# A change to a kernel

A Trainium2 kernel in Tile for eight cores. Each change is traced through the code before it is run; then its result is given, and at the end why.

## The inputs

From the reference program:

~~~python
kernel_name = 'mk_macaron_d1_jaxref_r8_c31123'
_drawn_inputs = setup_float32
def setup_float32(seed: int=0):
    np.random.seed(seed)
    _w = jnp.asarray
    def _L0_attn_setup():
        import jax, jax.numpy as jnp
        import numpy as np
        HIDDEN = 128
        HEADS = 16
        HEAD_DIM = HIDDEN // HEADS
        key = jax.random.key(0)
        ks = jax.random.split(key, 9)
        s = 1.0 / np.sqrt(HIDDEN)
        def lin(kw, kb):
            W = jax.random.uniform(kw, (HIDDEN, HIDDEN), jnp.float32, -s, s)
            b = jax.random.uniform(kb, (HIDDEN,), jnp.float32, -s, s)
            return (W, b)
        Wq, bq = lin(ks[0], ks[1])
        Wk, bk = lin(ks[2], ks[3])
        Wv, bv = lin(ks[4], ks[5])
        Wo, bo = lin(ks[6], ks[7])
        x = jax.random.normal(ks[8], (2, 256, HIDDEN), jnp.float32)
        return {'x': x, 'Wq': Wq, 'bq': bq, 'Wk': Wk, 'bk': bk, 'Wv': Wv, 'bv': bv, 'Wo': Wo, 'bo': bo}
    _L0_attn_in = _L0_attn_setup()
    def _L0_ffn_setup():
        import jax, jax.numpy as jnp
        import numpy as np
        K = 2
        key = jax.random.key(0)
        ks = jax.random.split(key, 7)
        B, S, D, E = (2, 256, 128, 8)
        H = 4 * D
        sd = 1.0 / np.sqrt(D)
        sh = 1.0 / np.sqrt(H)
        return {'x': jax.random.normal(ks[0], (B, S, D), jnp.float32), 'Wr': jax.random.normal(ks[1], (D, E), jnp.float32) * sd, 'br': jax.random.normal(ks[2], (E,), jnp.float32) * sd, 'W1': jax.random.normal(ks[3], (E, D, H), jnp.float32) * sd, 'b1': jax.random.normal(ks[4], (E, H), jnp.float32) * sd, 'W2': jax.random.normal(ks[5], (E, H, D), jnp.float32) * sh, 'b2': jax.random.normal(ks[6], (E, D), jnp.float32) * sh}
    _L0_ffn_in = _L0_ffn_setup()
    _d = {'L0_attn_x': _L0_attn_in['x'], 'L0_attn_Wq': _L0_attn_in['Wq'], 'L0_attn_bq': _L0_attn_in['bq'], 'L0_attn_Wk': _L0_attn_in['Wk'], 'L0_attn_bk': _L0_attn_in['bk'], 'L0_attn_Wv': _L0_attn_in['Wv'], 'L0_attn_bv': _L0_attn_in['bv'], 'L0_attn_Wo': _L0_attn_in['Wo'], 'L0_attn_bo': _L0_attn_in['bo'], 'L0_ffn_Wr': _L0_ffn_in['Wr'], 'L0_ffn_br': _L0_ffn_in['br'], 'L0_ffn_W1': _L0_ffn_in['W1'], 'L0_ffn_b1': _L0_ffn_in['b1'], 'L0_ffn_W2': _L0_ffn_in['W2'], 'L0_ffn_b2': _L0_ffn_in['b2']}
    _x0 = _d['L0_attn_x']
    _d['L0_attn_x'] = jax.random.normal(jax.random.fold_in(jax.random.key(0), 1), (8, 512, 128), dtype=_x0.dtype)
    del _x0
    return _d
def setup_float32(seed=0):
    import zlib
    import numpy as np
    out = dict(_drawn_inputs(seed))
    spreads = {}
    factors = {'L0_attn_Wq': 2.751, 'L0_attn_bq': 8.0, 'L0_attn_Wk': 2.67, 'L0_attn_bk': 8.0}
    for name, (base, spread) in spreads.items():
        noise = np.random.default_rng([zlib.crc32(name.encode()), seed]).standard_normal(out[name].shape)
        drawn = base * np.exp(spread * noise) if base else spread * noise
        out[name] = jnp.asarray(drawn.astype(out[name].dtype))
    for name, factor in factors.items():
        out[name] = (out[name] * factor).astype(out[name].dtype)
    return out
def setup_inputs():
    return {k: jnp.asarray(v).astype(jnp.bfloat16) for k, v in setup_float32(0).items()}
~~~

## The kernel

This version passes the check below.

~~~python
import numpy as np
from concourse import mybir, bass
F32 = mybir.dt.float32
BF = mybir.dt.bfloat16
I32 = mybir.dt.int32
ACTF = mybir.ActivationFunctionType
OP = mybir.AluOpType
AX = mybir.AxisListType
ET = mybir.EngineType
P = 128
E = 8
S = 512
SCALE = float(1.0 / np.sqrt(8))
BOUND = 60.0
def input_shard_spec():
    return {"L0_attn_x": (("core_a", "core_b", "hbm"), None, None)}
def run(*gens):
    live = [[g, n] for g, n in gens]
    while live:
        for it in list(live):
            for _ in range(it[1]):
                try:
                    next(it[0])
                except StopIteration:
                    live.remove(it)
                    break
def kernel(tc, ins, outs):
    nc = tc.nc
    out = outs[0]
    g = lambda n: ins["L0_" + n]
    nc.scalar.preload_act_table_set("natural_log_exp_and_others")
    with (
        tc.sbuf_pool(name="const", bufs=1) as cp,
        tc.sbuf_pool(name="big", bufs=1) as bp,
        tc.sbuf_pool(name="work", bufs=2) as wp,
    ):
        BANKS = {"S": 1, "up": 4, "ph": 2, "acc": 1, "po": 1}
        phase = {}
        def ps(tag, shape, dt=F32, name=None):
            return phase["pool"].tile(list(shape), dt, name=name or tag, tag=tag, bufs=BANKS[tag])
        xs = bp.tile([P, 4, P], BF, name="xs")
        nc.sync.dma_start(out=xs[:], in_=g("attn_x")[0].rearrange("(p c) d -> p c d", c=4))
        ident = cp.tile([P, P], BF, name="ident")
        identf = cp.tile([P, P], F32, name="identf")
        warm = cp.tile([P, 512], BF, name="warm")
        b1p = cp.tile([P, 512], BF, name="b1p")
        b2p = cp.tile([P, P], BF, name="b2p")
        brow = cp.tile([P, P], BF, name="brow")
        onesb = cp.tile([P, P], BF, name="onesb")
        eps = cp.tile([P, 1], F32, name="eps")
        nc.vector.memset(ident[:], 1.0)
        nc.vector.memset(warm[:], 0.0)
        nc.gpsimd.affine_select(out=ident[:], in_=ident[:], pattern=[[-1, P]], compare_op=OP.is_equal,
                                fill=0.0, base=0, channel_multiplier=1)
        nc.vector.memset(b1p[:], 0.0)
        nc.vector.memset(eps[:], 1e-5)
        nc.vector.memset(b2p[:], 0.0)
        nc.vector.memset(brow[:], 0.0)
        nc.vector.memset(onesb[:], 1.0)
        wr = cp.tile([P, E], BF, name="wr")
        brb = cp.tile([P, E], BF, name="brb")
        w1 = bp.tile([P, E, 512], BF, name="w1")
        w2 = bp.tile([P, E, 4, P], BF, name="w2")
        w1v = g("ffn_W1").rearrange("e d h -> d e h")
        w2v = g("ffn_W2").rearrange("e (p c) d -> p e c d", c=4)
        nc.scalar.dma_start(out=b1p[0:8], in_=g("ffn_b1")[:, :])
        nc.scalar.dma_start(out=wr[:], in_=g("ffn_Wr")[:, :])
        nc.scalar.dma_start(out=brb[:], in_=g("ffn_br")[:].partition_broadcast(P))
        for i in range(4):
            nc.sync.dma_start(out=w1[:, 2 * i:2 * i + 2], in_=w1v[:, 2 * i:2 * i + 2])
        for i in range(4):
            nc.sync.dma_start(out=w2[:, 2 * i:2 * i + 2], in_=w2v[:, 2 * i:2 * i + 2])
            if i == 0:
                nc.sync.dma_start(out=b2p[0:8], in_=g("ffn_b2")[:, :])
        wqkvo = bp.tile([P, 4, P], BF, name="wqkvo")
        bvb = cp.tile([P, P], BF, name="bvb")
        bob = cp.tile([P, P], BF, name="bob")
        for i, n in enumerate(["Wq", "Wk", "Wv", "Wo"]):
            nc.sync.dma_start(out=wqkvo[:, i], in_=g("attn_" + n)[:, :])
        nc.sync.dma_start(out=brow[0:1], in_=g("attn_bq")[:].rearrange("(o p) -> o p", o=1))
        nc.sync.dma_start(out=brow[1:2], in_=g("attn_bk")[:].rearrange("(o p) -> o p", o=1))
        nc.sync.dma_start(out=bvb[:], in_=g("attn_bv")[:].partition_broadcast(P))
        nc.sync.dma_start(out=bob[:], in_=g("attn_bo")[:].partition_broadcast(P))
        sel = cp.tile([P, E, P], BF, name="sel")
        nc.gpsimd.tensor_copy(sel[:], ident[:, 0:E].unsqueeze(2).to_broadcast([P, E, P]))
        cent = cp.tile([P, P], BF, name="cent")
        nc.vector.tensor_scalar(cent[:], ident[:], -1.0 / P, None, OP.add)
        b1s = cp.tile([P, 512], BF, name="b1s")
        nc.vector.tensor_scalar(b1s[:], b1p[:], 1.0 / P, None, OP.mult)
        wgp = cp.tile([P, 8, P], BF, name="wgp")
        nc.gpsimd.memset(wgp[:, 0:4], 0.0)
        nc.gpsimd.tensor_copy(identf[:], ident[:])
        vaug = bp.tile([P, 4, 16, 9], BF, name="vaug")
        oslow = bp.tile([P, 4, P], BF, name="oslow")
        x1 = bp.tile([P, 4, P], F32, name="x1")
        x1b = bp.tile([P, 4, P], F32, name="x1b")
        x2 = bp.tile([P, 4, P], F32, name="x2")
        kT = bp.tile([P, S], BF, name="kT")
        qc = bp.tile([P, S], BF, name="qc")
        qT = bp.tile([P, 4, S], BF, name="qT")
        fin = bp.tile([P, 4, P], BF, name="fin")
        wrf = cp.tile([P, E], F32, name="wrf")
        cw = cp.tile([P, E], F32, name="cw")
        bT = cp.tile([P, 2], F32, name="bT")
        wT = bp.tile([P, 4, P], BF, name="wT")
        w1c = bp.tile([P, E, 512], BF, name="w1c")
        mx = cp.tile([P, 4], F32, name="mx")
        flag = cp.tile([P, 1], I32, name="flag")
        def prep_w1(e):
            pc = ps("up", (P, 512), F32, "pc")
            nc.tensor.matmul(pc[:], sel[:, e], b1s[:], start=True, stop=False)
            nc.tensor.matmul(pc[:], cent[:], w1[:, e], start=False, stop=True)
            nc.scalar.copy(w1c[:, e].rearrange("p (c i) -> p c i", c=4), pc[:].rearrange("p (i c) -> p c i", c=4))
        def ln_stats(src, n):
            st = wp.tile([P, n, 6], F32, name=f"st{n}")
            mv = wp.tile([P, n, 2], F32, name=f"mv{n}")
            for c in range(n):
                nc.vector.bn_stats(st[:, c], src[:, c])
            for c in range(n):
                nc.vector.bn_aggr(mv[:, c], st[:, c])
            lv = wp.tile([P, n], F32, name=f"lv{n}")
            nc.scalar.activation(lv[:], mv[:, :, 1], ACTF.Ln, bias=eps[:])
            rs = wp.tile([P, n], F32, name=f"rs{n}")
            nc.scalar.activation(rs[:], lv[:], ACTF.Exp, scale=-0.5)
            nm = wp.tile([P, n], F32, name=f"nm{n}")
            nc.vector.scalar_tensor_tensor(nm[:], mv[:, :, 0], -1.0, rs[:], OP.mult, OP.mult)
            return rs, nm
        def normalized_T(src, n, rs, nm, plus, name):
            xn = wp.tile([P, n, P], BF, name=f"xn{n}")
            for c in range(n):
                nc.vector.tensor_scalar(xn[:, c], src[:, c], rs[:, c:c + 1], nm[:, c:c + 1], OP.mult, OP.add)
            pt = ps("ph", (P, n * P), BF, "pt")
            for c in range(n):
                nc.tensor.transpose(pt[:, c * P:(c + 1) * P], xn[:, c], ident[:])
            xT = wp.tile([P, n * P], BF, name=name + str(n))
            if plus:
                nc.vector.tensor_scalar(xT[:], pt[:], plus, None, OP.add)
            else:
                nc.vector.tensor_copy(xT[:], pt[:])
            return xT
        def router(src, n, c0, rs, nm, f32, res):
            dt = F32 if f32 else BF
            pt = ps("ph", (P, n * P), dt, "ptr")
            for c in range(n):
                nc.tensor.transpose(pt[:, c * P:(c + 1) * P], src[:, c], (identf if f32 else ident)[:])
            xT = wp.tile([P, n * P], dt, name=f"xT{n}{f32}")
            nc.scalar.copy(xT[:], pt[:])
            yield
            pr = ps("ph", (P, n, E), F32, "pr")
            for c in range(n):
                nc.tensor.matmul(pr[:, c], xT[:, c * P:(c + 1) * P], (wrf if f32 else wr)[:], start=True, stop=True)
            bc = [P, n, E]
            t = wp.tile(bc, F32, name=f"t{n}")
            nc.gpsimd.tensor_tensor(t[:], cw[:].unsqueeze(1).to_broadcast(bc), nm[:].unsqueeze(2).to_broadcast(bc), OP.mult)
            nc.gpsimd.tensor_tensor(t[:], t[:], brb[:].unsqueeze(1).to_broadcast(bc), OP.add)
            sc = wp.tile(bc, F32, name=f"sc{n}")
            nc.vector.tensor_tensor(sc[:], pr[:], rs[:].unsqueeze(2).to_broadcast(bc), OP.mult)
            nc.vector.tensor_tensor(sc[:], sc[:], t[:], OP.add)
            m8 = wp.tile([P, n, 8], F32, name=f"m8{n}")
            for c in range(n):
                nc.vector.max(m8[:, c], sc[:, c])
            ex = wp.tile(bc, F32, name=f"ex{n}")
            nc.vector.tensor_tensor(ex[:], sc[:], m8[:, :, 0:1].to_broadcast(bc), OP.subtract)
            nc.scalar.activation(ex[:], ex[:], ACTF.Exp)
            pe = wp.tile(bc, F32, name=f"pe{n}")
            nc.vector.tensor_tensor(pe[:], sc[:], m8[:, :, 1:2].to_broadcast(bc), OP.is_ge)
            nc.vector.tensor_tensor(pe[:], pe[:], ex[:], OP.mult)
            sm = wp.tile([P, n], F32, name=f"sm{n}")
            nc.vector.tensor_reduce(out=sm[:], in_=pe[:], axis=AX.X, op=OP.add)
            nc.vector.reciprocal(sm[:], sm[:])
            wg = wgp[:, (4 if f32 else 0) + c0:(4 if f32 else 0) + c0 + n]
            nc.vector.scalar_tensor_tensor(wg[:, :, 0:E], pe[:], 0.5, sm[:].unsqueeze(2).to_broadcast(bc), OP.mult, OP.mult)
            yield
            pw = ps("ph", (P, n * P), BF, "pw")
            for c in range(n):
                nc.tensor.transpose(pw[:, c * P:(c + 1) * P], wg[:, c], ident[:])
            nc.scalar.copy(res[:], pw[:])
            yield
        def ffn(xo, wgT, n, src, dst, act, phtag="ph", late=()):
            N = n * P
            kk = 512 // N
            hts = {}
            wb = wp.tile([P, E, N], BF, name=f"wb{n}")
            box = {}
            def weights():
                m = 512 // N
                box["acc"] = acc = ps("acc", (P, n, P), F32)
                for c in range(n):
                    nc.tensor.matmul(acc[:, c], wgT[:, c * P:(c + 1) * P], b2p[:], start=(c == 0), stop=False,
                                     skip_group_check=True)
                for e0 in range(0, E, m):
                    pb = ps(phtag, (P, m, N), F32, "pb")
                    for i in range(m):
                        nc.tensor.matmul(pb[:, i], sel[:, e0 + i], wgT[:], start=True, stop=True)
                    i = 0
                    while i < m:
                        k = i
                        while k < m and ((e0 + k) in act) == ((e0 + i) in act):
                            k += 1
                        d = wb[:, e0 + i:e0 + k]
                        if (e0 + i) in act:
                            nc.vector.tensor_tensor(d, pb[:, i:k], xo[:].unsqueeze(1).to_broadcast([P, k - i, N]), OP.mult)
                        else:
                            nc.scalar.copy(d, pb[:, i:k])
                        i = k
                    yield
            def up(e):
                hts[e] = hT = wp.tile([P, 4, N], BF, name=f"hT{n}", bufs=4)
                rhs = wb[:, e] if e in act else xo[:]
                for k0 in range(0, 4, kk):
                    ph = ps(phtag, (P, kk, N), F32, "ph")
                    for k in range(kk):
                        nc.tensor.matmul(ph[:, k], w1c[:, e, (k0 + k) * P:(k0 + k + 1) * P], rhs, start=True, stop=True)
                    d = hT[:, k0:k0 + kk]
                    if e in act or e in late:
                        nc.scalar.activation(d, ph[:], ACTF.Relu)
                    else:
                        nc.vector.scalar_tensor_tensor(d, ph[:], 0.0, wb[:, e].unsqueeze(1).to_broadcast([P, kk, N]),
                                                       OP.max, OP.mult)
                    yield
            def down(e):
                acc = box["acc"]
                for k in range(4):
                    for c in range(n):
                        nc.tensor.matmul(acc[:, c], hts[e][:, k, c * P:(c + 1) * P], w2[:, e, k],
                                         start=False, stop=(k == 3 and e == E - 1), skip_group_check=True)
            if not late:
                yield from weights()
            for e in range(E):
                yield from up(e)
                if late and e == late[-1]:
                    yield from weights()
                    for l in late:
                        nc.vector.tensor_tensor(hts[l][:], hts[l][:], wb[:, l].unsqueeze(1).to_broadcast([P, 4, N]), OP.mult)
                        if l != e:
                            down(l)
                elif e and e - 1 not in late[:-1]:
                    down(e - 1)
                    yield
            down(E - 1)
            nc.vector.tensor_tensor(dst, box["acc"][:], src, OP.add)
            yield
        def head(src, n, c0, f32, res):
            rs, nm = ln_stats(src, n)
            yield
            res["xo"] = normalized_T(src, n, rs, nm, 1.0, f"xo{f32}")
            yield
            res["wgT"] = wp.tile([P, n * P], BF, name=f"wgT{n}{f32}")
            yield from router(src, n, c0, rs, nm, f32, res["wgT"])
        def drain(gen):
            for _ in gen:
                pass
        def qkv(h):
            cs = slice(2 * h, 2 * h + 2)
            ts = slice(h * 256, (h + 1) * 256)
            src = x1[:, cs]
            rs, nm = ln_stats(src, 2)
            nc.gpsimd.tensor_tensor(x1b[:, cs], src, bob[:].unsqueeze(1).to_broadcast([P, 2, P]), OP.add)
            yield
            anT = normalized_T(src, 2, rs, nm, 0.0, "anT")
            yield
            pq = ps("ph", (P, 2, 256), F32, "pq")
            nc.tensor.matmul(pq[:, 0], wT[:, 0], anT[:], start=True, stop=True)
            nc.tensor.matmul(pq[:, 1], wT[:, 1], anT[:], start=True, stop=True)
            nc.scalar.activation(qc[:, ts], pq[:, 0], ACTF.Identity, bias=bT[:, 0:1])
            nc.vector.tensor_scalar(kT[:, ts], pq[:, 1], bT[:, 1:2], None, OP.add)
            for j in range(4):
                nc.vector.tensor_scalar(qT[:, j, ts], qc[:, ts], maskj[:, j:j + 1], None, OP.mult)
            yield
            pv = ps("ph", (P, 2, P), F32, "pv")
            for c in range(2):
                nc.tensor.matmul(pv[:, c], anT[:, c * P:(c + 1) * P], wT[:, 2], start=True, stop=True)
            nc.vector.tensor_tensor(vaug[:, cs, :, 0:8], pv[:].rearrange("p c (h d) -> p c h d", d=8),
                                    bvb[:].rearrange("p (h d) -> p h d", d=8).unsqueeze(1).to_broadcast([P, 2, 16, 8]), OP.add)
            sq = wp.tile([P, 2, 256], BF, name="sq")
            nc.gpsimd.tensor_tensor(sq[:, 0], qc[:, ts], qc[:, ts], OP.mult)
            nc.gpsimd.tensor_tensor(sq[:, 1], kT[:, ts], kT[:, ts], OP.mult)
            yield
            pn = ps("ph", (P, 2, 256), F32, "pn")
            nc.tensor.matmul(pn[:], hblk[:].rearrange("p h d -> p (h d)"), sq[:], start=True, stop=True)
            nc.vector.tensor_reduce(out=mx[:, 2 * h:2 * h + 2], in_=pn[:], axis=AX.X, op=OP.max)
            yield
        def check():
            m2 = wp.tile([P, 2], F32, name="m2")
            nc.vector.tensor_tensor(m2[:], mx[:, 0:2], mx[:, 2:4], OP.max)
            okb = wp.tile([P, 1], BF, name="okb")
            nc.vector.tensor_tensor(m2[:, 0:1], m2[:, 0:1], m2[:, 1:2], OP.mult)
            nc.vector.tensor_scalar(okb[:], m2[:, 0:1], BOUND * BOUND * 8.0, None, OP.is_le)
            pf = ps("ph", (P, 1), F32, "pf")
            nc.tensor.matmul(pf[:], onesb[:], okb[:], start=True, stop=True)
            nc.vector.tensor_scalar(flag[:], pf[:], 127.5, None, OP.is_lt)
        class Attn:
            def __init__(self, c0, n):
                self.c0, self.n, self.po, self.pend, self.first = c0, n, None, None, True
            def scores(self, kc, js):
                n = self.n
                sp = ps("S", (P, 4, len(js), n * P), F32, "sp")
                for jj, j in enumerate(js):
                    for gi in range(4):
                        nc.tensor.matmul(sp[:, gi, jj], kT[32 * gi:32 * gi + 32, kc * P:(kc + 1) * P],
                                         qT[32 * gi:32 * gi + 32, j, self.c0 * P:(self.c0 + n) * P],
                                         start=True, stop=True)
                pT = wp.tile([P, 4, len(js), n * P], BF, name=f"pT{n}", bufs=4)
                for gi in range(4):
                    nc.scalar.activation(pT[:, gi], sp[:, gi], ACTF.Exp, scale=SCALE)
                return kc, js, pT
            def values(self, kc, js, pT):
                if self.po is None:
                    self.po = ps("po", (P, self.n, 16, 9), F32)
                for gi in range(4):
                    for jj, j in enumerate(js):
                        h = 4 * gi + j
                        for c in range(self.n):
                            nc.tensor.matmul(self.po[:, c, h], pT[:, gi, jj, c * P:(c + 1) * P], vaug[:, kc, h],
                                             start=self.first, stop=(kc == 3), skip_group_check=True)
                            self.first = False
            def steps(self, kcs, last=False):
                m = 4 // self.n
                for kc in kcs:
                    for j0 in range(0, 4, m):
                        u = self.scores(kc, list(range(j0, j0 + m)))
                        if self.pend is not None:
                            self.values(*self.pend)
                        self.pend = u
                        yield
                if last:
                    self.values(*self.pend)
                    yield
            def project(self):
                n, po = self.n, self.po
                cs = slice(self.c0, self.c0 + n)
                ri = wp.tile([P, n, 16], F32, name=f"ri{n}")
                nc.vector.reciprocal(ri[:], po[:, :, :, 8])
                on = wp.tile([P, n, P], BF, name=f"on{n}")
                nc.vector.tensor_tensor(on[:].rearrange("p c (h d) -> p c h d", d=8), po[:, :, :, 0:8],
                                        ri[:].unsqueeze(3).to_broadcast([P, n, 16, 8]), OP.mult)
                nc.vector.copy_predicated(on[:], flag[:].unsqueeze(2).to_broadcast([P, n, P]), oslow[:, cs])
                pt = ps("ph", (P, n * P), BF, "pto")
                for c in range(n):
                    nc.tensor.transpose(pt[:, c * P:(c + 1) * P], on[:, c], ident[:])
                oT = wp.tile([P, n * P], BF, name=f"oT{n}")
                nc.vector.tensor_copy(oT[:], pt[:])
                yield
                pa = ps("ph", (P, n, P), F32, "pa")
                for c in range(n):
                    nc.tensor.matmul(pa[:, c], oT[:, c * P:(c + 1) * P], wT[:, 3], start=True, stop=True)
                nc.vector.tensor_tensor(x2[:, cs], pa[:], x1b[:, cs], OP.add)
                yield
        def exact_attention():
            with tc.For_i(0, 4, 1) as c:
                with tc.For_i(0, 16, 1) as h:
                    qh = wp.tile([P, P], BF, name="qh")
                    nc.vector.tensor_scalar(qh[:], qc[:, bass.ds(c * P, P)], hsel[:, bass.ds(h, 1)], None, OP.mult)
                    vh = wp.tile([P, 4, 8], BF, name="vh")
                    nc.vector.tensor_copy(vh[:], vaug[:, :, bass.ds(h, 1), 0:8].rearrange("p k o d -> p k (o d)"))
                    sp = ps("ph", (P, S), F32, "sps")
                    nc.tensor.matmul(sp[:], qh[:], kT[:], start=True, stop=True)
                    m = wp.tile([P, 1], F32, name="m")
                    nc.vector.tensor_reduce(out=m[:], in_=sp[:], axis=AX.X, op=OP.max)
                    nc.vector.tensor_scalar(m[:], m[:], -SCALE, None, OP.mult)
                    pr = wp.tile([P, S], BF, name="prs")
                    rsum = wp.tile([P, 1], F32, name="rsum")
                    nc.scalar.activation(pr[:], sp[:], ACTF.Exp, scale=SCALE, bias=m[:], accum_out=rsum[:])
                    pt = ps("ph", (P, S), BF, "pts")
                    for kc in range(4):
                        nc.tensor.transpose(pt[:, kc * P:(kc + 1) * P], pr[:, kc * P:(kc + 1) * P], ident[:])
                    pT = wp.tile([P, S], BF, name="pTs")
                    nc.vector.tensor_copy(pT[:], pt[:])
                    po = ps("ph", (P, 8), F32, "pos")
                    for kc in range(4):
                        nc.tensor.matmul(po[:], pT[:, kc * P:(kc + 1) * P], vh[:, kc], start=(kc == 0), stop=(kc == 3))
                    nc.vector.reciprocal(rsum[:], rsum[:])
                    nc.vector.tensor_scalar(oslow[:].rearrange("p c d -> p (c d)")[:, bass.ds(c * P + h * 8, 8)], po[:],
                                            rsum[:], None, OP.mult)
        A, B = {}, {}
        maskj = cp.tile([P, 4], F32, name="maskj")
        hsel = cp.tile([P, 16], F32, name="hsel")
        hblk = cp.tile([P, 16, 8], BF, name="hblk")
        with tc.psum_pool(name="ps1", bufs=1, reuse_waits="tile") as phase["pool"]:
            pwarm = ps("acc", (P, 512), F32, "pwarm")
            for _ in range(9):
                nc.tensor.matmul(pwarm[:], warm[:, :P], warm[:], start=True, stop=True)
            hA, hB = head(xs[:, 0:2], 2, 0, False, A), head(xs[:, 2:4], 2, 2, False, B)
            next(hA)
            pcw = ps("po", (P, E), F32, "pcw")
            nc.tensor.matmul(pcw[:], onesb[:], wr[:], start=True, stop=True)
            nc.scalar.copy(cw[:], pcw[:])
            prep_w1(0)
            prep_w1(1)
            next(hA)
            drain(hA)
            prep_w1(2)
            prep_w1(3)
            fA = ffn(A["xo"], A["wgT"], 2, xs[:, 0:2], x1[:, 0:2], (3, 5, 7), "up", (0, 1))
            for _ in range(4):
                next(fA)
            def rest_of_prologue():
                for e in range(4, 8):
                    prep_w1(e)
                    yield
                nc.gpsimd.memset(wgp[:, 4:8], 0.0)
                nc.gpsimd.memset(vaug[:], 1.0)
                nc.gpsimd.memset(oslow[:], 0.0)
                nc.gpsimd.tensor_copy(wrf[:], wr[:])
                nc.vector.tensor_reduce(out=maskj[:], in_=ident[:].rearrange("p (g j d) -> p j g d", g=4, j=4),
                                        axis=AX.XY, op=OP.add)
                nc.vector.tensor_reduce(out=hsel[:], in_=ident[:].rearrange("p (h d) -> p h d", d=8), axis=AX.X, op=OP.add)
                nc.gpsimd.tensor_copy(hblk[:], hsel[:].unsqueeze(2).to_broadcast([P, 16, 8]))
                yield
                pb1 = ps("ph", (P, P), BF, "pb1")
                nc.tensor.transpose(pb1[:], brow[:], ident[:])
                nc.vector.tensor_copy(bT[:], pb1[:, 0:2])
                yield
                ptw = ps("ph", (P, 512), BF, "ptw")
                for i in range(4):
                    nc.tensor.transpose(ptw[:, i * P:(i + 1) * P], wqkvo[:, i], ident[:])
                nc.scalar.copy(wT[:].rearrange("p i o -> p (i o)"), ptw[:])
                yield
            run((fA, 1), (rest_of_prologue(), 1), (hB, 1))
        with tc.psum_pool(name="ps2", bufs=1, reuse_waits="tile") as phase["pool"]:
            a0, a1, a2 = Attn(0, 2), Attn(2, 1), Attn(3, 1)
            fB = ffn(B["xo"], B["wgT"], 2, xs[:, 2:4], x1[:, 2:4], (2, 5))
            run((qkv(0), 1), (fB, 2))
            a0s = a0.steps([0, 1])
            for _ in range(2):
                next(a0s)
                for _ in range(5):
                    next(fB, None)
            drain(fB)
            run((qkv(1), 1), (a0s, 1))
            check()
            run((a0.steps([2], False), 1))
            val = nc.values_load(flag[0:1, 0:1], engines=[ET.PE, ET.Activation, ET.DVE, ET.Pool, ET.SP], min_val=0, max_val=1)
            with tc.If(val != 0):
                exact_attention()
            run((a0.steps([3], True), 1))
            C, D, F = {}, {}, {}
            a1s, a2s = a1.steps([0, 1, 2, 3], True), a2.steps([0, 1, 2, 3], True)
            def block(a, c0, n, res, act):
                yield from a.project()
                yield from head(x2[:, c0:c0 + n], n, c0, True, res)
                yield from ffn(res["xo"], res["wgT"], n, x2[:, c0:c0 + n], fin[:, c0:c0 + n], act)
            f0 = block(a0, 0, 2, C, (3, 6))
            run((a1s, 1), (f0, 3))
            f1 = block(a1, 2, 1, D, (1, 4, 6))
            run((a2s, 1), (f1, 1), (f0, 3))
            f2 = block(a2, 3, 1, F, (1, 3, 5, 7))
            run((f2, 1), (f1, 1), (f0, 1))
        ov = out[:, :, :].rearrange("r (p c) d -> p r c d", c=4)
        for h, (lo, hi) in enumerate(((0, 3), (3, 4))):
            recv = bp.tile([P, E, hi - lo, P], BF, name=f"recv{h}")
            with tc.collective(replica_groups=[list(range(8))], shared_outs=[recv[:]], sems=1) as cc:
                (rsem,) = cc.sems
                cc.remote_dma_broadcast_einops(recv[:], fin[:, lo:hi], remote_sem=rsem, repeat="R p c d -> S p R c d")
                cc.wait_inc(rsem, 16, acquire=[recv[:]])
            nc.sync.dma_start(out=ov[:, :, lo:hi], in_=recv[:])
~~~

## The check

Each version is built for the chip and then run in the instruction-level simulator with its race detector on. The run must end, and the outputs must be finite and agree with the reference within bounds. A version can fail by a data race, a semaphore race, a deadlock, NaN or inf, wrong values, a read of memory that it has not written, or a refusal by the build. The simulator fills memory that was never written with NaN and refuses most reads of bytes that still belong to an earlier tile. Tile gives a tile its slot at its first write; tiles of one tag take their slots in the order in which the code first writes them, while other ready work may be reordered; a deadlock over slots is found when the kernel is built. The race detector takes semaphore waits and drains, with what follows from them, as order. Queue order serves between TensorE's matmuls and transposes, except in the row-tile case below; on another engine it does not order a compute instruction's write after an earlier compute instruction's read, whatever the distance. It also counts as data races, when nothing orders them, two engines on one PSUM bank and 32-partition quadrant, reads included; two matmuls from different row tiles of one tiling mode into one bank and quadrant; and two Pool instructions in which different Q7 cores both read or both write the same 16 partitions, the cores being counted from each operand's start partition. A wait on an engine's compute instruction covers its earlier compute instructions. Most reads of SBUF or PSUM bytes last written under another tensor's name are refused, padding included.

## Change 1, to the kernel above

~~~diff
--- before.py
+++ after.py
@@ -14,16 +14,16 @@
 BOUND = 60.0
 def input_shard_spec():
     return {"L0_attn_x": (("core_a", "core_b", "hbm"), None, None)}
-def run(*gens):
-    live = [[g, n] for g, n in gens]
-    while live:
-        for it in list(live):
-            for _ in range(it[1]):
-                try:
-                    next(it[0])
-                except StopIteration:
-                    live.remove(it)
-                    break
+def run(first, *others):
+    while True:
+        for _ in range(first[1]):
+            try:
+                next(first[0])
+            except StopIteration:
+                return
+        for gen, n in others:
+            for _ in range(n):
+                next(gen, None)
 def kernel(tc, ins, outs):
     nc = tc.nc
     out = outs[0]
@@ -416,7 +416,10 @@
                     nc.tensor.transpose(ptw[:, i * P:(i + 1) * P], wqkvo[:, i], ident[:])
                 nc.scalar.copy(wT[:].rearrange("p i o -> p (i o)"), ptw[:])
                 yield
-            run((fA, 1), (rest_of_prologue(), 1), (hB, 1))
+            rp = rest_of_prologue()
+            run((fA, 1), (rp, 1), (hB, 1))
+            drain(rp)
+            drain(hB)
         with tc.psum_pool(name="ps2", bufs=1, reuse_waits="tile") as phase["pool"]:
             a0, a1, a2 = Attn(0, 2), Attn(2, 1), Attn(3, 1)
             fB = ffn(B["xo"], B["wgT"], 2, xs[:, 2:4], x1[:, 2:4], (2, 5))
@@ -428,6 +431,7 @@
                     next(fB, None)
             drain(fB)
             run((qkv(1), 1), (a0s, 1))
+            drain(a0s)
             check()
             run((a0.steps([2], False), 1))
             val = nc.values_load(flag[0:1, 0:1], engines=[ET.PE, ET.Activation, ET.DVE, ET.Pool, ET.SP], min_val=0, max_val=1)
@@ -436,16 +440,23 @@
             run((a0.steps([3], True), 1))
             C, D, F = {}, {}, {}
             a1s, a2s = a1.steps([0, 1, 2, 3], True), a2.steps([0, 1, 2, 3], True)
-            def block(a, c0, n, res, act):
+            def chain(a, c0, n, res):
                 yield from a.project()
                 yield from head(x2[:, c0:c0 + n], n, c0, True, res)
+            def second(c0, n, res, act):
                 yield from ffn(res["xo"], res["wgT"], n, x2[:, c0:c0 + n], fin[:, c0:c0 + n], act)
-            f0 = block(a0, 0, 2, C, (3, 6))
-            run((a1s, 1), (f0, 3))
-            f1 = block(a1, 2, 1, D, (1, 4, 6))
-            run((a2s, 1), (f1, 1), (f0, 3))
-            f2 = block(a2, 3, 1, F, (1, 3, 5, 7))
-            run((f2, 1), (f1, 1), (f0, 1))
+            ch0, ch1, ch2 = chain(a0, 0, 2, C), chain(a1, 2, 1, D), chain(a2, 3, 1, F)
+            def filler():
+                yield from ch0
+                yield from second(0, 2, C, (3, 6))
+                yield from ch1
+                yield from second(2, 1, D, (1, 4, 6))
+            fill = filler()
+            run((a1s, 1), (fill, 3))
+            run((a2s, 1), (ch1, 1), (fill, 3))
+            run((ch2, 1), (fill, 2))
+            drain(fill)
+            drain(second(3, 1, F, (1, 3, 5, 7)))
         ov = out[:, :, :].rearrange("r (p c) d -> p r c d", c=4)
         for h, (lo, hi) in enumerate(((0, 3), (3, 4))):
             recv = bp.tile([P, E, hi - lo, P], BF, name=f"recv{h}")
~~~

### Trace

1. The diff, in order.
 - `run` becomes `run(first, *others)`: it stops when `first` is exhausted, and the others are stepped with `next(gen, None)`.
 - End of pool ps1: `rp` and `hB` are drained after `run`.
 - `run((qkv(0), 1), (fB, 2))` is textually unchanged but now stops with `qkv(0)`. `drain(a0s)` is added.
 - `block` splits into `chain` (project, head) and `second` (ffn). `filler` strings ch0, second, ch1, second together. The schedule of the three attention parts changes. Tags touched: PSUM "po", "acc", "ph", "S"; work tags of n=1 and n=2. No shape or bufs count changes.

2. Prologue. `fA` is stepped four times first: kk = 512//256 = 2, so up(0) and up(1) give two yields each. Remaining: weights 4, e=2..7 three each (18), final 1, which is 23. `rp` has 4+1+1+1 = 7 yields and `hB` has 1+1+3 = 5. In 23 rounds both end, and the drains add nothing. Does up(4) precede prep_w1(4)? up(4) starts at fA step 11 (4+3+3+1), and prep_w1(4) is traced in round 1, prep_w1(7) in round 4. Each round also steps in the old order, so this section emits the old sequence.

3. Is work lost because `run` returns on StopIteration? The final statements of `ffn`, `qkv`, `steps`, `project` and `router` all precede a last `yield`, so a generator that has given its last yield has emitted everything. `qkv(0)` has five yields: five full rounds, and the sixth `next` returns. fB then stands at 10 of 28 (weights 4, up0 2, seven times 3, final 1).

4. The loop `for _ in range(2): next(a0s)` with five `next(fB, None)` now really interleaves: fB goes to 15 and 20, then `drain(fB)` emits the last 8, ending in the write of `x1[:, 2:4]`. Question: does a0s read anything not written? `a0.steps([0, 1])` reads `kT` columns 0..255, `qT[:, j, 0:256]` and `vaug[:, 0:2]`. `qkv(0)` writes `kT[:, ts]` and `qT[:, j, ts]` with ts = 0..255, and `vaug[:, cs, :, 0:8]` with cs = 0..2; the ninth column comes from `memset(vaug[:], 1.0)` in rp. `qkv(1)` reads `x1[:, 2:4]`, and its `ln_stats` starts after `drain(fB)`. All sources come first in the code.

5. PSUM during that overlap. ps2 holds S at 4·2·256·4 = 8192 B, four banks, plus ph 2, acc 1, po 1: eight banks. fB's open accumulation lives in "acc" while a0's lives in "po". The Trainium skill's PSUM page says a `first_mm` clears bits over the whole bank in the quadrants written, so two open groups that each start with `first_mm` in one bank and quadrant would lose sums; here the groups stand in separate tiles, each rounded up to a bank. The four row tiles in `scores` write `sp[:, gi, jj]`, 2·256·4 = 2048 B per gi, one bank each; for n=1, 4·128·4 is again 2048. No bank is shared between row tiles.

6. Can "ph" with two slots form a cycle under the new order? Every ph tile is taken, filled and read between two yields: `pt` then copy in `normalized_T`; `ptr` then `nc.scalar.copy(xT[:], pt[:])` before the yield; `pr` then the `sc` multiply; `pw` then copy; `pb` then its `d` writes; `ph` then Relu or max. No generator suspends while an unread ph tile remains, so no interleaving can strand one.

7. `run((qkv(1), 1), (a0s, 1))`: a0s has 4 yields (m = 2, two kcs), two already used, so both others come in rounds 1 and 2; `drain(a0s)` is empty. `pend` for kc=1 stays and is consumed by the first trip of `a0.steps([2])`. `check()` follows both `mx` halves. At the `If`, fB is finished and the live items are a0's po and one pending pT2 (four bufs), the same as before the change.

8. First overlap of the tail: `run((a1s, 1), (fill, 3))`. a1s has n=1, m=4: four steps plus one for `last`, five rounds. Round 1: a1 scores only; fill runs both halves of `a0.project` and ln. Round 2: a1 calls `values`, taking "po". The lone po slot needs a0.po's last reader, `po[:, :, :, 0:8]` in project, and that is traced in round 1. fill receives 15 steps: ch0's 7 (2+1+1+3), then 8 of second. `second` evaluates `res["xo"]` only when first stepped, after ch0 has set both keys.

9. Could fill reach ch1 too soon, before a1 has all its values? At 15 steps it is inside second(0), step 8 of 28. a1s is complete when this run returns. Next, `run((a2s, 1), (ch1, 1), (fill, 3))`: round 1 scores for a2, then ch1's first step reads a1.po; round 2 a2's `values` takes po after that reader. Order holds for the second handover as well. After five rounds ch1 stands at 5 of 7, its `xT1True` made and not yet read, and second(0) at 23 of 28.

10. `run((ch2, 1), (fill, 2))`: a2s ended with its `last` values, so `a2.project` has whole sums. Seven rounds give fill 14 steps: second(0) 24..28, ch1 6 and 7, then seven of second(2). ch1 is stepped by hand earlier and by `yield from` later, never while already executing, and a partly used generator continues where it stopped. At step 28 fin[:, 0:2] is written and acc read out.

11. "acc" has one slot. C's acc is taken in weights and read by the last `tensor_tensor` of second(0); D's is taken only after, in second(2); F's after `drain(fill)`. Strictly serial, so no earlier acc waits on a later one.

12. Work tags with two bufs where D and F overlap: xn1, xoTrue1, wgT1True, rs1, nm1, xT1True, sc1, m81 and the like see exactly two tiles, one from ch1 and one from ch2. So D's `xo` and `wgT` remain while F's are made. wb1 is D then F. The hT1 tag has four bufs; `down(e-1)` follows up(e), so the fifth finds the first read. For n=2, C's xoTrue2 and wgT2True are alone under those tags, while wb2's third tile follows fA's last reader. pT1, four bufs, holds at most a pending one plus the new one.

13. `wgp[:, 4:8]` is memset in rp; ch1 writes slot 6 and ch2 slot 7, columns 0..7, and the transposes read full rows with zeros elsewhere. x2 columns 2:3 and 3:4 are written in project before ln. fin[:, 0:2], 2:3 and 3:4 are each written once before the collectives. Arithmetic and act sets are the former ones, so values should match up to schedule.

14. Weighing: no new operand, tile or semaphore appears; only the trace order moves, and Tile derives the waits from it. The riskiest new access is a2's first `values` write into the single po slot while ch1 is spread over two callers; `(ch1, 1)` in round 1 puts a1.project's reads ahead of it. Next is the C/D/F sharing of acc, closed by the serial `filler` and `drain(fill)`. The forecast is a pass.

Verdict before the run: it passes the check (chance of passing: 92 in 100).

### Result

The version passed the check.

## Why change 1 passed

A near version deadlocked:

~~~text
concourse.bass_interp.DeadlockException: Deadlock detected!
Tile acc_1746 (needed by I-1747, InstMatmult from kernel.py::189) is waiting for a slot of tag 'acc' (without tag= or offset=, a tile's tag is its name) of pool 'ps2' (bufs=1); all of that tag's slots are held by acc_1653.
Tile hT1_1850 (needed by I-1856, InstActivation from kernel.py::216) is waiting for a slot of tag 'hT1' (without tag= or offset=, a tile's tag is its name) of pool 'work' (bufs=4); all of that tag's slots are held by hT1_1777, hT1_1791, hT1_1813, hT1_1835.
[cut]
~~~

From that version to this one:

~~~diff
--- before.py
+++ after.py
@@ -441,16 +441,21 @@
             C, D, F = {}, {}, {}
             a1s, a2s = a1.steps([0, 1, 2, 3], True), a2.steps([0, 1, 2, 3], True)
-            def block(a, c0, n, res, act):
+            def chain(a, c0, n, res):
                 yield from a.project()
                 yield from head(x2[:, c0:c0 + n], n, c0, True, res)
+            def second(c0, n, res, act):
                 yield from ffn(res["xo"], res["wgT"], n, x2[:, c0:c0 + n], fin[:, c0:c0 + n], act)
-            f0 = block(a0, 0, 2, C, (3, 6))
-            run((a1s, 1), (f0, 3))
-            f1 = block(a1, 2, 1, D, (1, 4, 6))
-            run((a2s, 1), (f1, 1), (f0, 3))
-            f2 = block(a2, 3, 1, F, (1, 3, 5, 7))
-            run((f2, 1), (f1, 1), (f0, 1))
-            drain(f1)
-            drain(f0)
+            ch0, ch1, ch2 = chain(a0, 0, 2, C), chain(a1, 2, 1, D), chain(a2, 3, 1, F)
+            def filler():
+                yield from ch0
+                yield from second(0, 2, C, (3, 6))
+                yield from ch1
+                yield from second(2, 1, D, (1, 4, 6))
+            fill = filler()
+            run((a1s, 1), (fill, 3))
+            run((a2s, 1), (ch1, 1), (fill, 3))
+            run((ch2, 1), (fill, 2))
+            drain(fill)
+            drain(second(3, 1, F, (1, 3, 5, 7)))
         ov = out[:, :, :].rearrange("r (p c) d -> p r c d", c=4)
         for h, (lo, hi) in enumerate(((0, 3), (3, 4))):
~~~

It holds because the second feed-forward stages run one after another. `acc` has one slot in ps2, and every `ffn` holds it from `weights()` until its last `tensor_tensor`. The n=1 stages D and F also share the four `hT1` slots.

In the near version `run((f2, 1), (f1, 1), (f0, 1))` interleaved D's and F's stages. With `run` returning when its first generator ends, f1 had done only 5 of 25 steps by then, so D led F by five. The order of `hT1` tiles recounts as D0, D1, D2, F0, D3, F1, D4, F2, D5, F3, D6. F's `down` matmuls write `acc`, so F0 to F3 could not be released until D let `acc` go. D's last `tensor_tensor` needed D6, which needed an `hT1` slot.

The message shows both halves: acc_1746 waits for acc_1653, and hT1_1850 waits for four held `hT1` tiles. It does not name owners. Likely acc_1746 is F's, acc_1653 D's and hT1_1850 D6's: its waiter is an InstActivation, and 6 is in D's act set while 4, F's next expert, is not in F's.

`filler` and `drain(fill)` finish D before `second(3, 1, F, ...)` first writes either tag. The original kernel was protected because its `run` finished f1 before f2 started. The rule, slots given at first write in code order, comes from the stated check.

On a chip. No chip run of this version is shown, and a pass in the simulator leaves that open.

The trace in hindsight. The forecast was right. Step 11 decided it: the stages take `acc` strictly one after another, and step 12 gives the matching `hT1` order, "`down(e-1)` follows up(e), so the fifth finds the first read".

Step 6 is false in "so no interleaving can strand one": in the near version the stalled InstActivation I-1856, needing hT1_1850, is by the code the reader of a `ph` tile, so a stage interleaving did hold up a reader within one step. That tile waits through `hT1`, a tag step 6 did not consider.

Step 14 ranks the `po` handover above `acc`; the near run failed on `acc` and `hT1`. Nor is that handover new, as step 14 calls it: in the original kernel f1's first step, which reads a1's `po`, also comes in round 1 of `run((a2s, 1), (f1, 1), (f0, 3))`, before a2's first `values` in round 2. The pass settles the `po` and `acc` handovers in the simulator.

To carry over. When generators that share a one-slot accumulator are rescheduled, list the first writes of every other tag they share too: a later stage waiting for the accumulator can hold the slots the earlier stage needs to finish.
